# A change to a kernel

A Trainium2 kernel in raw Bass. Each change is traced through the code before it is run; then its result is given, and at the end why.

## The inputs

From the reference program:

~~~python
kernel_name = 'mk_flamingo_gated_d2_seqx_r8_5a8bd6'
~~~

The reference program's inputs, by name, type and shape:

~~~text
x: float32 [2, 512, 128]
ctx_512: float32 [2, 77, 64]
g_xattn: float32 [2]
g_ffn: float32 [2]
L0_xattn_Wq: float32 [128, 1024]
L0_xattn_Wk: float32 [64, 1024]
L0_xattn_Wv: float32 [64, 1024]
L0_xattn_Wo: float32 [1024, 128]
L0_xattn_bo: float32 [128]
L0_ffn_w_gate: float32 [512, 128]
L0_ffn_w_up: float32 [512, 128]
L0_ffn_w_down: float32 [128, 512]
L1_xattn_ln1_g: float32 [128]
L1_xattn_ln1_b: float32 [128]
L1_xattn_ln2_g: float32 [128]
L1_xattn_ln2_b: float32 [128]
L1_xattn_a1_wq: float32 [16, 128, 32]
L1_xattn_a1_wk: float32 [16, 128, 32]
L1_xattn_a1_wv: float32 [16, 128, 32]
L1_xattn_a1_li1_w: float32 [512, 128]
L1_xattn_a1_li1_b: float32 [128]
L1_xattn_a1_lnx_g: float32 [128]
L1_xattn_a1_lnx_b: float32 [128]
L1_xattn_a1_lny_g: float32 [128]
L1_xattn_a1_lny_b: float32 [128]
L1_xattn_a1_ln3_g: float32 [128]
L1_xattn_a1_ln3_b: float32 [128]
L1_xattn_a1_li2_w: float32 [128, 512]
L1_xattn_a1_li2_b: float32 [512]
L1_xattn_a1_li3_w: float32 [512, 128]
L1_xattn_a1_li3_b: float32 [128]
L1_xattn_a2_wq: float32 [16, 128, 32]
L1_xattn_a2_wk: float32 [16, 64, 32]
L1_xattn_a2_wv: float32 [16, 64, 32]
L1_xattn_a2_li1_w: float32 [512, 128]
L1_xattn_a2_li1_b: float32 [128]
L1_xattn_a2_lnx_g: float32 [128]
L1_xattn_a2_lnx_b: float32 [128]
L1_xattn_a2_lny_g: float32 [64]
L1_xattn_a2_lny_b: float32 [64]
L1_xattn_a2_ln3_g: float32 [128]
L1_xattn_a2_ln3_b: float32 [128]
L1_xattn_a2_li2_w: float32 [128, 512]
L1_xattn_a2_li2_b: float32 [512]
L1_xattn_a2_li3_w: float32 [512, 128]
L1_xattn_a2_li3_b: float32 [128]
L1_ffn_Wr: float32 [8, 128]
L1_ffn_W1: float32 [8, 128, 512]
L1_ffn_b1: float32 [8, 512]
L1_ffn_W2: float32 [8, 512, 128]
L1_ffn_b2: float32 [8, 128]
~~~

## The kernel

This version passes the check below. Parts that the changes do not touch are left out, as marked.

~~~python
from contextlib import ExitStack
import numpy as np
import concourse.bass as bass
import concourse.mybir as mybir
from concourse.alu_op_type import AluOpType as ALU
F32 = mybir.dt.float32
F32R = mybir.dt.float32r
BF16 = mybir.dt.bfloat16
ACT = mybir.ActivationFunctionType
AX = mybir.AxisListType
P = 128
NB = 2
NT = 4
TOK = NT * P
M = 77
CD = 64
H = 16
HS = 80
NCH = H * HS // P
HID = 512
NF = HID // P
D0 = 64
D1 = 32
HG = P // D1
NG = H // HG
NSTEP = NG * NB
EPS = 1e-5
MAGIC = 1.5 * 2.0 ** 23
PT_SLOTS = 6
ROWS = ["bo", "ln1_g", "ln1_b", "a1_li1_b", "a1_li3_b", "ln2_g", "ln2_b", "a2_li1_b", "a2_li3_b", "b2"]
COLS = ["a1_lnx_g", "a1_lnx_b", "a1_lny_g", "a1_lny_b", "a1_ln3_g", "a1_ln3_b", "a1_li2_b",
        "a2_lnx_g", "a2_lnx_b", "a2_lny_g", "a2_lny_b", "a2_ln3_g", "a2_ln3_b", "a2_li2_b", "f1_b1"]
COL_WIDTH = {c: NF if c in ("a1_li2_b", "a2_li2_b", "f1_b1") else 1 for c in COLS}
COL_AT = {c: sum(COL_WIDTH[x] for x in COLS[:n]) for n, c in enumerate(COLS)}
NCOL = sum(COL_WIDTH.values())
NROW = len(ROWS) * P + 4
LN_SITES = ["x", "f0", "outer", "ln1", "a1", "a1f", "ln2", "a2", "a2f", "f1"]
LN_TRANSPOSED = ["x", "a1", "a1f", "a2", "a2f", "f1"]
FFNS = ["a1f", "a2f", "f1"]
CROSS = ["l0", "a2"]
def build(nc, x, ctx_in, w64, w128, wf0, wa1, wa2, wa2kv, wf1, rows, cols, out):
    with ExitStack() as st:
        def sb(name, shape, dt=F32):
            return st.enter_context(nc.sbuf_tensor(name, shape, dt))
        def sem(name):
            return st.enter_context(nc.semaphore(name))
# ... lines 47 to 50 left out
        x1 = sb("x1", [P, NB, NT, P])
        xb = sb("xb", [P, NB, NT, P])
        xo = sb("xo", [P, NB, NT, P])
# ... lines 54 to 62 left out
        FK = at["FK"].rearrange("p (b n) -> p b n", b=NB)
        FV = at["FV"].rearrange("p (b n) -> p b n", b=NB)
        VO = at["VO"].rearrange("p (b k c) -> p b k c", b=NB, k=NCH)
# ... lines 66 to 68 left out
        PT = arena[:, 0:PT_SLOTS * NT * TOK].rearrange("p (s j n) -> p s j n", s=PT_SLOTS, j=NT)
# ... lines 70 to 73 left out
        V = early[:, :].rearrange("p (t n) -> p t n", t=NB * NT)
# ... lines 75 to 87 left out
        wf1_sb = sb("wf1_sb", [P, 2 * HID + 8])
        rows_sb = sb("rows_sb", [P, NROW])
        cols_sb = sb("cols_sb", [P, NCOL])
        halves = {k: sb(k, [P, TOK], F32R) for k in ("qh", "ql", "kh", "kl")}
        Qs = sb("Qs", [P, 2, HG, TOK], F32R)
        Ks = sb("Ks", [P, 2, HG, TOK], F32R)
        ident = sb("ident", [P, P])
        identb = sb("identb", [P, P], BF16)
        ones = sb("ones", [P, P])
# ... lines 97 to 111 left out
        hmx, hinv = sb("hmx", [P, NB, NT]), sb("hinv", [P, NB, NT])
        nmx, den, rden = sb("nmx", [P, 4, 8]), sb("den", [P, 4, 8]), sb("rden", [P, 4, 8])
        nm1, den1 = sb("nm1", [P, 8, NT]), sb("den1", [P, 8, NT])
        rd1 = sb("rd1", [P, HG, NT])
        rdx = xn[:, 0, :, :].rearrange("p t (h d) -> p t h d", d=D1)
        RT = xn[:, 1, :, :].rearrange("p t n -> p (t n)")
        lg, le = sb("lg", [P, NB, NT, 8]), sb("le", [P, NB, NT, 8])
        lmx, lsum, pg = sb("lmx", [P, NB, NT]), sb("lsum", [P, NB, NT]), sb("pg", [P, NB, NT])
        ps = st.enter_context(nc.psum_tensor("ps", [P, 8, TOK], F32))
        BANKS = {"S0": (0, 2), "S1": (2, 4), "T0": (4, 5), "T1": (5, 6), "A": (6, 7), "B": (7, 8)}
        def bank(res, k=0):
            return ps[:, BANKS[res][0] + k, :]
        def pair(res):
            return ps[:, BANKS[res][0]:BANKS[res][1], :]
        def bank16(res):
            return bank(res).bitcast(BF16)
# ... lines 128 to 134 left out
        dve_step = sem("dve_step")
# ... lines 136 to 151 left out
        f0_done = sem("f0_done")
        hi_ready = sem("hi_ready")
        lo_ready = sem("lo_ready")
        stack_q, stack_k = sem("stack_q"), sem("stack_k")
        V_act, V_dve = sem("V_act"), sem("V_dve")
        nm1_ready, exp1_done, masked = sem("nm1_ready"), sem("exp1_done"), sem("masked")
        pt_act, pt_dve, pv1_done = sem("pt_act"), sem("pt_dve"), sem("pv1_done")
        rd1_ready, rdx_ready, RT_ready, OT_ready = (sem("rd1_ready"), sem("rdx_ready"), sem("RT_ready"),
                                                    sem("OT_ready"))
        gelu_done = sem("gelu_done")
        logits_ready, lexp_done = sem("logits_ready"), sem("lexp_done")
        out_ready, stored = sem("out_ready"), sem("stored")
# ... lines 164 to 166 left out
        where, filled_when, read_when = {}, {}, {}
        def claim(pe, res, key, read_by=None, filled_by=None):
            if res in last:
                pe.wait_ge(*last[res])
            if read_by is None:
                frees[res] += 1
                read_by = (bank_free[res], frees[res])
            if filled_by is None:
                fulls[res] += 1
                filled_by = (bank_full[res], fulls[res])
            where[key], filled_when[key], read_when[key], last[res] = res, filled_by, read_by, read_by
        def filled(ins, key):
            return ins.then_inc(filled_when[key][0], 1)
        def await_bank(eng, key):
            eng.wait_ge(*filled_when[key])
            return where[key]
        def release(ins, key):
            return ins.then_inc(read_when[key][0], 1)
        def nth(site, b):
            return LN_SITES.index(site) * NB + b + 1
        def nthT(site, b):
            return LN_TRANSPOSED.index(site) * NB + b + 1
        def col(name, k=0, n=P):
            return cols_sb[0:n, COL_AT[name] + k:COL_AT[name] + k + 1]
        def row(name):
            n = ROWS.index(name) * P
            return rows_sb[:, n:n + P]
        def row4(name):
            return row(name).unsqueeze(1).to_broadcast([P, NT, P])
        def out_bank(site, b):
            return "AB"[(b + (site == "li1")) % 2]
        FOLD = {
# ... lines 199 to 207 left out
        def proj_groups(site):
            n = FOLD[site]["n"]
            return [range(k, min(k + 3, n)) for k in range(0, n, 3)]
        def fold_groups(site):
            return [(p, ks) for p in range(FOLD[site]["per"]) for ks in proj_groups(site)]
        VO_GROUPS = [range(k, min(k + 4, NCH)) for k in range(0, NCH, 4)]
        n_proj = {s: len(proj_groups(s)) for s in CROSS}
        n_fold = {s: len(fold_groups(s)) for s in CROSS}
        def proj_before(site, kv):
            return sum(2 * n_proj[s] for s in CROSS[:CROSS.index(site)]) + kv * n_proj[site]
        def fold_before(site, kv):
            return sum(2 * n_fold[s] for s in CROSS[:CROSS.index(site)]) + kv * n_fold[site]
        FFN_W = {
# ... lines 221 to 224 left out
        NU = NB * NT * 2
        PIECES = [[(0, 0), (0, 1), (0, 2), (0, 3)], [(1, 1), (1, 2), (1, 3)], [(2, 2), (3, 2), (2, 3), (3, 3)]]
        NHB = NB * H
        def head(n):
            k = n // HG
            return k, k % NB, k // NB, n % HG
        @block.tensor
        def _(pe):
            def transposes(key, res, src, n, width=P, parts=P):
                for t in range(n):
                    m = pe.transpose(bank(res)[0:width, t * parts:(t + 1) * parts], src(t), ident[0:parts, 0:parts])
                filled(m, key)
            def ln_transposes(site, b):
                pe.wait_ge(xn_ready, nth(site, b))
                res = "AB"[b]
                claim(pe, res, ("ln", site, b), read_by=(ynT_ready, b + 1) if site == "a1" else
                      (xnT_ready, nthT(site, b)))
                transposes(("ln", site, b), res, lambda t: xn[:, b, t, :], NT)
            def ctx_transposes(name, src):
                claim(pe, "T0", name, read_by=(ctxT_ready, 1 + (name == "ctxnT")))
                for b in range(NB):
                    m = pe.transpose(bank("T0")[0:CD, b * M:(b + 1) * M], src[:, b, :], ident[0:M, 0:M])
                filled(m, name)
# ... lines 248 to 334 left out
            def ffn_down(site, b):
                w2 = FFN_W[site][1]
                pe.wait_ge(gelu_done, FFNS.index(site) * NB + b + 1)
                res = out_bank(site, b)
                claim(pe, res, ("out", site, b))
                for t in range(NT):
                    for k in range(NF):
                        m = pe.matmul(bank(res)[:, t * P:(t + 1) * P], hid[:, b, k, t * P:(t + 1) * P],
                                      w2[:, k * P:(k + 1) * P], start=(k == 0), stop=(k == NF - 1))
                filled(m, ("out", site, b))
# ... lines 345 to 394 left out
            ln_transposes("a1", 0)
            ln_transposes("a1", 1)
            pe.wait_ge(loaded["wa1"], 16)
            def project(k, which):
                b, g = k % NB, k // NB
                if which == "q":
                    pe.wait_ge(xnT_ready, nthT("a1", b))
                else:
                    pe.wait_ge(ynT_ready, b + 1)
                w, src = (wa1_sb[:, 0, :], xnT) if which == "q" else (wa1_sb[:, 1, :], ynT)
                claim(pe, "B", (which, k), read_by=(lo_ready, 2 * k + 1 + (which == "k")))
                filled(pe.matmul(bank("B"), w[:, g * P:(g + 1) * P], src[:, b, :], start=True, stop=True),
                       (which, k))
            def scores(n, u):
                k, b, g, j = head(n)
                res = f"S{u}"
                claim(pe, res, ("s1", n, u), read_by=(exp1_done, NT * n + 2 * u + 2))
                for q in range(2):
                    i = 2 * u + q
                    m = pe.matmul(bank(res, q), Qs[:, k % 2, j, i * P:(i + 1) * P], Ks[:, k % 2, j, :],
                                  start=True, stop=True)
                filled(m, ("s1", n, u))
            def p_transposes(n, piece):
                res = f"T{(3 * n + piece) % 2}"
                blocks = PIECES[piece]
                pe.wait_ge(masked, NT * n + max(i for i, _ in blocks) + 1)
                claim(pe, res, ("p1", n, piece),
                      read_by=((pt_dve, 2 * n + 1), (pt_act, n + 1), (pt_dve, 2 * n + 2))[piece])
                transposes(("p1", n, piece), res,
                           lambda q: pring[:, n % 2, blocks[q][0], blocks[q][1] * P:(blocks[q][1] + 1) * P],
                           len(blocks))
            def values(k):
                b, g = k % NB, k // NB
                n1 = HG * (k + 1)
                pe.wait_ge(pt_act, n1)
                pe.wait_ge(pt_dve, 2 * n1)
                claim(pe, "A", ("o1", k), read_by=(OT_ready, k + 1), filled_by=(pv1_done, k + 1))
                for jb in reversed(range(NT)):
                    width = (jb + 1) * P
                    for h in range(HG):
                        slot = (HG * k + h) % PT_SLOTS
                        m = pe.matmul(bank("A")[h * D1:(h + 1) * D1, 0:width],
                                      V[:, b * NT + jb, (g * HG + h) * D1:(g * HG + h + 1) * D1],
                                      PT[:, slot, jb, 0:width], start=(jb == NT - 1), stop=(jb == 0))
                filled(m, ("o1", k))
                pe.wait_ge(rdx_ready, k + 1)
                claim(pe, "B", ("rt", k), read_by=(RT_ready, k + 1))
                transposes(("rt", k), "B", lambda t: rdx[:, t, :, :].rearrange("p h d -> p (h d)"), NT)
            project(0, "q")
            project(0, "k")
            for t in range(NB * NT):
                b = t // NT
                pe.wait_ge(ynT_ready, b + 1)
                claim(pe, f"T{t % 2}", ("v", t), read_by=((V_act, V_dve)[t % 2], t // 2 + 1))
                filled(pe.matmul(bank(f"T{t % 2}"), ynT[:, b, t % NT * P:(t % NT + 1) * P], wa1_sb[:, 2, :],
                                 start=True, stop=True), ("v", t))
            for n in range(NHB + 2):
                if n < NHB:
                    k = n // HG
                    if n % HG == 0:
                        pe.wait_ge(stack_q, 16 * 16 * (k + 1))
                        pe.wait_ge(stack_k, 16 * 16 * (k + 1))
                    scores(n, 0)
                if n >= 2 and (n - 2) % HG == HG - 1:
                    if n - 2 == HG - 1:
                        pe.wait_ge(V_act, NB * NT // 2)
                        pe.wait_ge(V_dve, NB * NT // 2)
                    values((n - 2) // HG)
                if 1 <= n <= NHB:
                    p_transposes(n - 1, 0)
                    p_transposes(n - 1, 1)
                if n < NHB:
                    scores(n, 1)
                if 1 <= n <= NHB:
                    p_transposes(n - 1, 2)
                if n < NHB and k + 1 < NSTEP and n % HG < 2:
                    project(k + 1, "qk"[n % HG])
            def li1(b):
                pe.wait_ge(OT_ready, NSTEP - 1 + b)
                res = out_bank("li1", b)
                claim(pe, res, ("out", "li1", b))
                for t in range(NT):
                    for g in range(NG):
                        m = pe.matmul(bank(res)[:, t * P:(t + 1) * P], hid[:, b, g, t * P:(t + 1) * P],
                                      wa1_sb[:, 3, g * P:(g + 1) * P], start=(g == 0), stop=(g == NG - 1))
                filled(m, ("out", "li1", b))
# ... lines 481 to 511 left out
        def _(sp):
            sp.dma_start(ctx_sb[:, :, :], ctx_in).then_inc(loaded["ctx"], 16)
            sp.dma_start(r[:, :, :, :], x).then_inc(loaded["x"], 16)
            sp.dma_start(early[0:CD, 2048:4096], w64).then_inc(loaded["w64"], 16)
            sp.dma_start(early[:, 0:2048], w128).then_inc(loaded["w128"], 16)
            sp.dma_start(rows_sb[:, :], rows.to_broadcast([P, NROW])).then_inc(loaded["rows"], 16)
            sp.dma_start(cols_sb[:, :], cols).then_inc(loaded["cols"], 16)
            sp.dma_start(wf0_sb, wf0).then_inc(loaded["wf0"], 16)
            sp.dma_start(wa1_sb[:, :, :], wa1).then_inc(loaded["wa1"], 16)
            sp.dma_start(wa2kv_sb[:, :, :], wa2kv).then_inc(loaded["wa2kv"], 16)
            sp.dma_start(wa2_sb[:, :, :], wa2).then_inc(loaded["wa2"], 16)
            sp.dma_start(wf1_sb[:, :], wf1).then_inc(loaded["wf1"], 16)
            for k in range(NSTEP):
                for name, stack, halves_of, done in (("q", Qs, "hhll", stack_q), ("k", Ks, "hlhl", stack_k)):
                    sp.wait_ge(lo_ready, 2 * k + (1 if name == "q" else 2))
                    if k >= 2 and name == "q":
                        await_bank(sp, ("s1", HG * (k - 1) - 1, 1))
                    for j in range(HG):
                        for c in range(4):
                            src = halves[name + halves_of[c]]
                            sp.dma_start(stack[c * D1:(c + 1) * D1, k % 2, j, :].bitcast(F32),
                                         src[j * D1:(j + 1) * D1, :].bitcast(F32)).then_inc(done, 16)
            for b in range(NB):
                sp.wait_ge(out_ready, b + 1)
                sp.dma_start(out[:, b, :, :], xo[:, b, :, :]).then_inc(stored, 16)
            sp.wait_ge(stored, 16 * NB)
        @block.gpsimd
        def _(pool):
            pool.memset(ident[:, :], 0.0).then_inc(pool_step, 1)
            pool.memset(ones[:, :], 1.0).then_inc(pool_consts, 1)
            pool.memset(minus_half[:, :], -0.5).then_inc(pool_consts, 1)
            pool.wait_ge(pool_step, 1)
            pool.affine_select(out=ident[:, :], in_=ident[:, :], compare_op=ALU.not_equal, fill=1.0, base=0,
                               pattern=[[-1, P]], channel_multiplier=1).then_inc(pool_consts, 1)
            pool.wait_ge(pool_consts, 3)
            pool.tensor_copy(identb[:, :], ident[:, :]).then_inc(pool_consts, 2)
            def zero_pads():
                for f in (FK, FV):
                    for b in range(NB):
                        pads = f[:, b, :].rearrange("p (h s) -> p h s", s=HS)[:, :, M:HS]
                        pool.memset(pads, 0.0).then_inc(pads_zero, 1)
                for s in range(2):
                    pads = Pc[:, s, :].rearrange("p (h s) -> p h s", s=HS)[:, :, M:HS]
                    pool.memset(pads, 0.0).then_inc(pads_zero, 1)
            def power(site):
                for b in range(NB):
                    pool.wait_ge(var_ready, nth(site, b))
                    pool.tensor_tensor(rstd[:, b, :], var[:, b, :], minus_half[:, :], ALU.pow).then_inc(rstd_ready, 1)
            zero_pads()
            power("x")
            pool.wait_ge(cvar_ready, 1)
            pool.tensor_tensor(crstd[:, :], cvar[:, :], minus_half[0:M, 0:NB], ALU.pow).then_inc(crstd_ready, 1)
            for site in ("f0", "outer", "ln1", "a1"):
                power(site)
            def repeat_sums(k):
                pool.wait_ge(rd1_ready, k + 1)
                pool.tensor_copy(rdx[:, :, :, :],
                                 rd1[:, :, :].rearrange("p h t -> p t h").unsqueeze(3)
                                 .to_broadcast([P, NT, HG, D1])).then_inc(rdx_ready, 1)
            for n in range(NHB):
                for i in range(NT):
                    pool.wait_ge(exp1_done, NT * n + i + 1)
                    blk = pring[:, n % 2, i, i * P:(i + 1) * P]
                    pool.affine_select(out=blk, in_=blk, compare_op=ALU.is_gt, fill=0.0, base=0,
                                       pattern=[[1, P]], channel_multiplier=-1).then_inc(masked, 1)
                if n and n % HG == 0:
                    repeat_sums(n // HG - 1)
            repeat_sums(NSTEP - 1)
            pool.wait_ge(pv1_done, NSTEP)
            zero_pads()
            for site in ("a1f", "ln2", "a2", "a2f", "f1"):
                power(site)
        @block.scalar
        def _(act):
            steps = [0]
            def settle(ins):
                steps[0] += 1
                ins.then_inc(act_step, 1)
                act.wait_ge(act_step, steps[0])
            def ln_evac(site, b, names=None, dst=None, last=True):
                key = ("ln", site, b)
                res = await_bank(act, key)
                dst = xnT if dst is None else dst
                if names:
                    ins = act.activation(dst[:, b, :], bank(res), ACT.Identity, bias=col(names[1]),
                                         scale=col(names[0]))
                else:
                    ins = act.activation(dst[:, b, :], bank(res), ACT.Copy)
                if last:
                    release(ins, key)
                else:
                    ins.then_inc(xnT_ready, 1)
            def fold(site):
                f = FOLD[site]
                for kv in range(2):
                    for n, ks in enumerate(proj_groups(site)):
                        key = ("proj", site, kv, n)
                        res = await_bank(act, key)
                        if kv == 1 and n == 0:
                            await_bank(act, ("fold", site, 0, n_fold[site] - 1))
                        ins = act.activation(pr[:, ks[0]:ks[-1] + 1, :].rearrange("p k n -> p (k n)"),
                                             bank(res)[:, 0:len(ks) * NB * M], ACT.Copy)
                        release(ins, key)
            def cross(site):
# ... lines 616 to 618 left out
                for i in range(NU + 1):
# ... lines 620 to 629 left out
                    if i >= 1:
# ... lines 631 to 634 left out
                        key = ("pt", site, j, "T0")
                        await_bank(act, key)
                        c0 = j % 2 * 5 + 2
                        ins = act.activation(PTc[:, j // 2 % 2, c0:c0 + 3, :].rearrange("p k n -> p (k n)"),
                                             bank("T0")[:, 0:3 * P], ACT.Copy)
                        release(ins, key)
            def gelu(site, b):
                for k in range(NF):
                    key = ("up", site, b, k // 2)
                    res = await_bank(act, key)
                    ins = act.activation(hid[:, b, k, :], bank(res, k % 2), ACT.Gelu, bias=col(FFN_W[site][2], k))
                    if k % 2:
                        release(ins, key)
            act.wait_ge(loaded["rows"], 16)
            act.activation(tg[:, :], rows_sb[:, len(ROWS) * P:NROW], ACT.Tanh).then_inc(gates_ready, 1)
            await_bank(act, "ctxT")
            release(act.activation(ctxT[:, :], bank("T0")[0:CD, 0:NB * M], ACT.Copy), "ctxT")
            ln_evac("x", 0)
# ... lines 653 to 655 left out
            for b in range(NB):
                await_bank(act, ("xq", b))
                release(act.activation(xqT[:, b, :], bank16("T0")[:, 0:TOK], ACT.Copy),
                        ("xq", b))
            for n in range(NB * NT + 2):
                if n < NB * NT:
                    b, t = n // NT, n % NT
                    act.wait_ge(dg_ready, b + 1)
                    res = await_bank(act, ("gu", n))
                    if n >= 2:
                        act.wait_ge(hround_ready, n - 1)
                    act.activation(sg[:, n % 2, :], bank(res, 0), ACT.Silu,
                                   scale=dg[:, b, t:t + 1]).then_inc(silu_ready, 1)
                if 1 <= n <= NB * NT:
                    j = n - 1
                    act.wait_ge(hround_ready, j + 1)
                    if j >= 2:
                        await_bank(act, ("hq", j - 2))
                    act.activation(hqb[:, j % 2, :], hq_f[:, j % 2, :], ACT.Copy, bias=-MAGIC).then_inc(hq_ready, 1)
            for b in range(NB):
                ln_evac("a1", b, ("a1_lnx_g", "a1_lnx_b"), last=False)
                ln_evac("a1", b, ("a1_lny_g", "a1_lny_b"), dst=ynT)
            def high_half(k, which):
                if k:
                    act.wait_ge(stack_q if which == "q" else stack_k, 16 * 16 * k)
                await_bank(act, (which, k))
                act.activation(halves[which + "h"][:, :], bank("B"), ACT.Copy,
                               scale=float(D1) ** -0.5 if which == "q" else 1.0).then_inc(hi_ready, 1)
            def sums_across(k):
                await_bank(act, ("rt", k))
                release(act.activation(RT[:, :], bank("B"), ACT.Copy), ("rt", k))
            high_half(0, "q")
            high_half(0, "k")
            for t in range(NB * NT):
                if t % 2 == 0:
                    key = ("v", t)
                    res = await_bank(act, key)
                    release(act.activation(V[:, t, :], bank(res), ACT.Copy), key)
            for n in range(NHB + 1):
                for u in range(2):
                    if n < NHB:
                        act.wait_ge(nm1_ready, 2 * n + u + 1)
                        res = where[("s1", n, u)]
                        for q in range(2):
                            i = 2 * u + q
                            ins = act.activation(pring[:, n % 2, i, :], bank(res, q), ACT.Exp,
                                                 bias=nm1[:, n % 8, i:i + 1], accum_out=den1[:, n % 8, i:i + 1])
                            ins.then_inc(exp1_done, 1)
                    if u == 0 and n >= 1:
                        key = ("p1", n - 1, 1)
                        res = await_bank(act, key)
                        if n - 1 >= PT_SLOTS:
                            act.wait_ge(pv1_done, (n - 1 - PT_SLOTS) // HG + 1)
                        ins = act.activation(PT[:, (n - 1) % PT_SLOTS, 1:NT, P:2 * P],
                                             bank(res)[:, 0:3 * P].rearrange("p (j n) -> p j n", j=3), ACT.Copy)
                        release(ins, key)
                k = n // HG
                if n > HG and n % HG == 1:
                    sums_across(k - 1)
                if n < NHB and k + 1 < NSTEP and n % HG < 2:
                    high_half(k + 1, "qk"[n % HG])
            sums_across(NSTEP - 1)
            await_bank(act, "ctxnT")
            release(act.activation(ctxnT[:, :], bank("T0")[0:CD, 0:NB * M], ACT.Identity,
                                   bias=col("a2_lny_b", n=CD), scale=col("a2_lny_g", n=CD)),
# ... lines 721 to 742 left out
        def _(dve):
            steps = [0]
            def did(ins):
                steps[0] += 1
                ins.then_inc(dve_step, 1)
                return ins
            freed = []
            def read_out(ins, key):
                freed.append(read_when[key])
                release(ins, key)
            def settle():
                dve.wait_ge(dve_step, steps[0])
                while freed:
                    dve.wait_ge(*freed.pop(0))
            def ln_stats(site, b, src):
                for t in range(NT):
                    did(dve.bn_stats(stats[:, b, t, :], src[:, b, t, :]))
                settle()
                for t in range(NT):
                    did(dve.bn_aggr(mv[:, b, t, :], stats[:, b, t, :]))
                settle()
                dve.tensor_scalar(var[:, b, :], mv[:, b, :, 1], EPS, None, ALU.add).then_inc(var_ready, 1)
# ... lines 765 to 780 left out
            def ln(site, src, affine=None, dst=None):
                for b in range(NB):
                    ln_stats(site, b, src)
                for b in range(NB):
                    ln_norm(site, b, src, affine, dst)
# ... lines 786 to 795 left out
                            ins = dve.tensor_scalar(dst, src[:, :, b, :], f["scale"] if kv == 0 else 1.0, None,
                                                    ALU.mult)
# ... lines 798 to 833 left out
            def out4(site, b):
                key = ("out", site, b)
                return bank(await_bank(dve, key)).rearrange("p (t n) -> p t n", t=NT), key
# ... lines 837 to 899 left out
            for n in range(NB * NT + 1):
                if n < NB * NT:
                    b, t = n // NT, n % NT
                    h = hh_[:, n % 2, :]
                    await_bank(dve, ("gu", n))
                    dve.wait_ge(silu_ready, n + 1)
                    res = where[("gu", n)]
# ... lines 907 to 923 left out
                if n >= 1:
                    j = n - 1
                    if j >= 2:
                        dve.wait_ge(f0_done, j - 1)
                    res = await_bank(dve, ("hq", j))
                    release(dve.tensor_copy(hqT[:, j % 2, :], bank16(res)[:, 0:HID]), ("hq", j))
            for b in range(NB):
# ... lines 931 to 942 left out
            ln("outer", r)
            ln("ln1", xn, ("ln1_g", "ln1_b"), x1)
            ln("a1", x1)
            def low_half(k, which):
                scale = float(D1) ** -0.5 if which == "q" else 1.0
                dve.wait_ge(hi_ready, 2 * k + (1 if which == "q" else 2))
                if k:
                    dve.wait_ge(stack_q if which == "q" else stack_k, 16 * 16 * k)
                await_bank(dve, (which, k))
                ins = dve.scalar_tensor_tensor(halves[which + "l"][:, :], bank("B"), scale,
                                               halves[which + "h"][:, :].bitcast(F32), ALU.mult, ALU.subtract)
                release(ins, (which, k))
            low_half(0, "q")
            low_half(0, "k")
            for t in range(NB * NT):
                if t % 2:
                    key = ("v", t)
                    res = await_bank(dve, key)
                    release(dve.tensor_copy(V[:, t, :], bank(res)), key)
            for b in range(NB):
                did(dve.tensor_tensor(xb[:, b, :, :], x1[:, b, :, :], row4("a1_li1_b"), ALU.add))
            def pt_copy(n, piece):
                key = ("p1", n, piece)
                res = await_bank(dve, key)
                if n >= PT_SLOTS:
                    dve.wait_ge(pv1_done, (n - PT_SLOTS) // HG + 1)
                slot = n % PT_SLOTS
                if piece == 0:
                    dst, src = PT[:, slot, :, 0:P], bank(res).rearrange("p (j n) -> p j n", j=NT)
                else:
                    dst, src = PT[:, slot, 2:4, 2 * P:4 * P], bank(res).rearrange("p (j n) -> p j n", j=2)
                release(dve.tensor_copy(dst, src), key)
            def normalise(k):
                b, g = k % NB, k // NB
                dve.wait_ge(RT_ready, k + 1)
                await_bank(dve, ("o1", k))
                release(dve.tensor_tensor(hid[:, b, g, :], bank("A"), RT[:, :], ALU.mult),
                        ("o1", k))
            for n in range(NHB + 1):
                for u in range(2):
                    if n < NHB:
                        res = await_bank(dve, ("s1", n, u))
                        dve.tensor_reduce(nm1[:, n % 8, 2 * u:2 * u + 2], pair(res), AX.X, ALU.max,
                                          negate=True).then_inc(nm1_ready, 1)
                    if n >= 1:
                        pt_copy(n - 1, 2 * u)
                k = n // HG
                if n >= 1 and n % HG == 0:
                    dve.wait_ge(exp1_done, NT * n)
                    j0 = HG * (k - 1) % 8
                    dve.reciprocal(rd1[:, :, :], den1[:, j0:j0 + HG, :]).then_inc(rd1_ready, 1)
                if n > HG and n % HG == 1:
                    normalise(k - 1)
                if n < NHB and k + 1 < NSTEP and n % HG < 2:
                    low_half(k + 1, "qk"[n % HG])
            normalise(NSTEP - 1)
            for b in (0, 1):
                src, key = out4("li1", b)
                read_out((dve.tensor_tensor(xo[:, b, :, :], src, xb[:, b, :, :], ALU.add)), key)
# ... lines 1002 to 1040 left out
            for b in range(NB):
                await_bank(dve, ("logits", b))
                src = bank("T0")[:, 0:NT * 8].rearrange("p (t e) -> p t e", e=8)
                did(dve.tensor_reduce(lmx[:, b, :], src, AX.X, ALU.max))
# ... lines 1045 to 1065 left out
def kernel(**inp):
# ... lines 1067 to 1069 left out
    E = 7
    def chunks(w):
        return w.reshape(-1, P, w.shape[1]).transpose(1, 0, 2)
    def heads(w):
        return w.transpose(1, 0, 2).reshape(w.shape[1], -1)
    def tall(v):
        v = v if v.size % P == 0 else np.concatenate([v, np.zeros(P - v.size, v.dtype)])
        return v.reshape(-1, P).T
# ... lines 1078 to 1103 left out
    for name, v in data.items():
        arrays["in_" + name] = np.ascontiguousarray(v)
        args[name] = nc.dram_tensor("in_" + name, v.shape, mybir.dt.from_np(v.dtype), kind="ExternalInput").ap()
    args["out"] = nc.dram_tensor("out_0", (P, NB, NT, P), F32, kind="ExternalOutput").ap()
# ... lines 1108 to 1111 left out
~~~

## The check

Each version is built for the chip and then run in the instruction-level simulator with its race detector on. The run must end, and the outputs must be finite and agree with the reference within bounds. A version can fail by a data race, a semaphore race, a deadlock, NaN or inf, wrong values, a read of memory that it has not written, or a refusal by the build. The simulator fills memory that was never written with NaN and refuses most reads of bytes that still belong to an earlier tile.

## Change 1, to the kernel above

~~~diff
--- before.py
+++ after.py
@@ -88,9 +88,11 @@
         wf1_sb = sb("wf1_sb", [P, 2 * HID + 8])
         rows_sb = sb("rows_sb", [P, NROW])
         cols_sb = sb("cols_sb", [P, NCOL])
-        halves = {k: sb(k, [P, TOK], F32R) for k in ("qh", "ql", "kh", "kl")}
-        Qs = sb("Qs", [P, 2, HG, TOK], F32R)
-        Ks = sb("Ks", [P, 2, HG, TOK], F32R)
+        halves = {k: sb(k, [P, NB, TOK], F32R) for k in ("qh", "ql")}
+        for k, place in (("kh", xo), ("kl", xb)):
+            halves[k] = place[:, :, :, :].rearrange("p b t n -> p b (t n)").bitcast(F32R)
+        Qs = sb("Qs", [P, HG, NB, TOK], F32R)
+        Ks = sb("Ks", [P, HG, NB, TOK], F32R)
         ident = sb("ident", [P, P])
         identb = sb("identb", [P, P], BF16)
         ones = sb("ones", [P, P])
@@ -112,7 +114,6 @@
         hmx, hinv = sb("hmx", [P, NB, NT]), sb("hinv", [P, NB, NT])
         nmx, den, rden = sb("nmx", [P, 4, 8]), sb("den", [P, 4, 8]), sb("rden", [P, 4, 8])
         nm1, den1 = sb("nm1", [P, 8, NT]), sb("den1", [P, 8, NT])
-        rd1 = sb("rd1", [P, HG, NT])
         rdx = xn[:, 0, :, :].rearrange("p t (h d) -> p t h d", d=D1)
         RT = xn[:, 1, :, :].rearrange("p t n -> p (t n)")
         lg, le = sb("lg", [P, NB, NT, 8]), sb("le", [P, NB, NT, 8])
@@ -152,12 +153,11 @@
         f0_done = sem("f0_done")
         hi_ready = sem("hi_ready")
         lo_ready = sem("lo_ready")
-        stack_q, stack_k = sem("stack_q"), sem("stack_k")
+        stack_q, stack_k = [sem(f"stack_q{j}") for j in range(HG)], [sem(f"stack_k{j}") for j in range(HG)]
         V_act, V_dve = sem("V_act"), sem("V_dve")
         nm1_ready, exp1_done, masked = sem("nm1_ready"), sem("exp1_done"), sem("masked")
         pt_act, pt_dve, pv1_done = sem("pt_act"), sem("pt_dve"), sem("pv1_done")
-        rd1_ready, rdx_ready, RT_ready, OT_ready = (sem("rd1_ready"), sem("rdx_ready"), sem("RT_ready"),
-                                                    sem("OT_ready"))
+        rdx_ready, RT_ready, OT_ready = sem("rdx_ready"), sem("RT_ready"), sem("OT_ready")
         gelu_done = sem("gelu_done")
         logits_ready, lexp_done = sem("logits_ready"), sem("lexp_done")
         out_ready, stored = sem("out_ready"), sem("stored")
@@ -225,6 +225,12 @@
         NU = NB * NT * 2
         PIECES = [[(0, 0), (0, 1), (0, 2), (0, 3)], [(1, 1), (1, 2), (1, 3)], [(2, 2), (3, 2), (2, 3), (3, 3)]]
         NHB = NB * H
+        def projection(m):
+            return "qqkk"[m % 4], m % 2, m // 4
+        def halves_free(eng, m):
+            if m >= 4:
+                for stacked in stack_q if projection(m)[0] == "q" else stack_k:
+                    eng.wait_ge(stacked, 16 * 4 * (m // 4))
         def head(n):
             k = n // HG
             return k, k % NB, k // NB, n % HG
@@ -395,80 +401,94 @@
             ln_transposes("a1", 0)
             ln_transposes("a1", 1)
             pe.wait_ge(loaded["wa1"], 16)
-            def project(k, which):
-                b, g = k % NB, k // NB
+            def project(m):
+                which, b, g = projection(m)
                 if which == "q":
                     pe.wait_ge(xnT_ready, nthT("a1", b))
                 else:
                     pe.wait_ge(ynT_ready, b + 1)
                 w, src = (wa1_sb[:, 0, :], xnT) if which == "q" else (wa1_sb[:, 1, :], ynT)
-                claim(pe, "B", (which, k), read_by=(lo_ready, 2 * k + 1 + (which == "k")))
-                filled(pe.matmul(bank("B"), w[:, g * P:(g + 1) * P], src[:, b, :], start=True, stop=True),
-                       (which, k))
+                res = ("B", "A", "S0", "S1")[m] if m < 4 else "B"
+                claim(pe, res, ("qk", m), read_by=(lo_ready, m + 1))
+                filled(pe.matmul(bank(res), w[:, g * P:(g + 1) * P], src[:, b, :], start=True, stop=True), ("qk", m))
             def scores(n, u):
                 k, b, g, j = head(n)
                 res = f"S{u}"
                 claim(pe, res, ("s1", n, u), read_by=(exp1_done, NT * n + 2 * u + 2))
                 for q in range(2):
                     i = 2 * u + q
-                    m = pe.matmul(bank(res, q), Qs[:, k % 2, j, i * P:(i + 1) * P], Ks[:, k % 2, j, :],
+                    m = pe.matmul(bank(res, q), Qs[:, j, b, i * P:(i + 1) * P], Ks[:, j, b, :],
                                   start=True, stop=True)
                 filled(m, ("s1", n, u))
+            turn = [0]
+            def next_T():
+                turn[0] += 1
+                return f"T{turn[0] % 2}"
             def p_transposes(n, piece):
-                res = f"T{(3 * n + piece) % 2}"
+                res = next_T()
                 blocks = PIECES[piece]
                 pe.wait_ge(masked, NT * n + max(i for i, _ in blocks) + 1)
                 claim(pe, res, ("p1", n, piece),
-                      read_by=((pt_dve, 2 * n + 1), (pt_act, n + 1), (pt_dve, 2 * n + 2))[piece])
+                      read_by=((pt_act, n + 1), (pt_dve, 2 * n + 1), (pt_dve, 2 * n + 2))[piece])
                 transposes(("p1", n, piece), res,
                            lambda q: pring[:, n % 2, blocks[q][0], blocks[q][1] * P:(blocks[q][1] + 1) * P],
                            len(blocks))
-            def values(k):
+            def values(k, key_blocks):
                 b, g = k % NB, k // NB
-                n1 = HG * (k + 1)
-                pe.wait_ge(pt_act, n1)
-                pe.wait_ge(pt_dve, 2 * n1)
-                claim(pe, "A", ("o1", k), read_by=(OT_ready, k + 1), filled_by=(pv1_done, k + 1))
-                for jb in reversed(range(NT)):
+                if NT - 1 in key_blocks:
+                    n1 = HG * (k + 1)
+                    pe.wait_ge(pt_act, n1)
+                    pe.wait_ge(pt_dve, 2 * n1)
+                    claim(pe, "A", ("o1", k), read_by=(OT_ready, k + 1), filled_by=(pv1_done, k + 1))
+                for jb in key_blocks:
                     width = (jb + 1) * P
                     for h in range(HG):
                         slot = (HG * k + h) % PT_SLOTS
                         m = pe.matmul(bank("A")[h * D1:(h + 1) * D1, 0:width],
                                       V[:, b * NT + jb, (g * HG + h) * D1:(g * HG + h + 1) * D1],
                                       PT[:, slot, jb, 0:width], start=(jb == NT - 1), stop=(jb == 0))
-                filled(m, ("o1", k))
+                if 0 in key_blocks:
+                    filled(m, ("o1", k))
+            def sums_transposes(k):
                 pe.wait_ge(rdx_ready, k + 1)
-                claim(pe, "B", ("rt", k), read_by=(RT_ready, k + 1))
-                transposes(("rt", k), "B", lambda t: rdx[:, t, :, :].rearrange("p h d -> p (h d)"), NT)
-            project(0, "q")
-            project(0, "k")
+                res = next_T()
+                claim(pe, res, ("rt", k), read_by=(RT_ready, k + 1))
+                transposes(("rt", k), res, lambda t: rdx[:, t, :, :].rearrange("p h d -> p (h d)"), NT)
+            for m in range(4):
+                project(m)
             for t in range(NB * NT):
                 b = t // NT
                 pe.wait_ge(ynT_ready, b + 1)
                 claim(pe, f"T{t % 2}", ("v", t), read_by=((V_act, V_dve)[t % 2], t // 2 + 1))
                 filled(pe.matmul(bank(f"T{t % 2}"), ynT[:, b, t % NT * P:(t % NT + 1) * P], wa1_sb[:, 2, :],
                                  start=True, stop=True), ("v", t))
-            for n in range(NHB + 2):
+            pe.wait_ge(V_act, NB * NT // 2)
+            pe.wait_ge(V_dve, NB * NT // 2)
+            for n in range(NHB + 3):
+                k = (n - 1) // HG - 1
                 if n < NHB:
-                    k = n // HG
-                    if n % HG == 0:
-                        pe.wait_ge(stack_q, 16 * 16 * (k + 1))
-                        pe.wait_ge(stack_k, 16 * 16 * (k + 1))
+                    if n % (NB * HG) < HG:
+                        pe.wait_ge(stack_q[n % HG], 16 * 4 * (n // (NB * HG) + 1))
+                        pe.wait_ge(stack_k[n % HG], 16 * 4 * (n // (NB * HG) + 1))
                     scores(n, 0)
-                if n >= 2 and (n - 2) % HG == HG - 1:
-                    if n - 2 == HG - 1:
-                        pe.wait_ge(V_act, NB * NT // 2)
-                        pe.wait_ge(V_dve, NB * NT // 2)
-                    values((n - 2) // HG)
+                if n >= HG and n % HG == 1:
+                    values(k, (3,))
+                if n >= HG and n % HG == 2:
+                    values(k, (1, 0))
                 if 1 <= n <= NHB:
                     p_transposes(n - 1, 0)
                     p_transposes(n - 1, 1)
                 if n < NHB:
                     scores(n, 1)
+                if n >= HG and n % HG == 1:
+                    values(k, (2,))
+                if n >= HG and n % HG == 2:
+                    sums_transposes(k)
                 if 1 <= n <= NHB:
                     p_transposes(n - 1, 2)
-                if n < NHB and k + 1 < NSTEP and n % HG < 2:
-                    project(k + 1, "qk"[n % HG])
+                g, e = n // (NB * HG) + 1, n % (NB * HG) - 1
+                if g < NG and 0 <= e < 4:
+                    project(4 * g + e)
             def li1(b):
                 pe.wait_ge(OT_ready, NSTEP - 1 + b)
                 res = out_bank("li1", b)
@@ -521,16 +541,16 @@
             sp.dma_start(wa2kv_sb[:, :, :], wa2kv).then_inc(loaded["wa2kv"], 16)
             sp.dma_start(wa2_sb[:, :, :], wa2).then_inc(loaded["wa2"], 16)
             sp.dma_start(wf1_sb[:, :], wf1).then_inc(loaded["wf1"], 16)
-            for k in range(NSTEP):
-                for name, stack, halves_of, done in (("q", Qs, "hhll", stack_q), ("k", Ks, "hlhl", stack_k)):
-                    sp.wait_ge(lo_ready, 2 * k + (1 if name == "q" else 2))
-                    if k >= 2 and name == "q":
-                        await_bank(sp, ("s1", HG * (k - 1) - 1, 1))
-                    for j in range(HG):
+            for g in range(NG):
+                for j in range(HG):
+                    if g:
+                        await_bank(sp, ("s1", NB * HG * (g - 1) + HG + j, 1))
+                    for name, stack, halves_of, done in (("q", Qs, "hhll", stack_q), ("k", Ks, "hlhl", stack_k)):
+                        sp.wait_ge(lo_ready, 4 * g + (2 if name == "q" else 4))
                         for c in range(4):
                             src = halves[name + halves_of[c]]
-                            sp.dma_start(stack[c * D1:(c + 1) * D1, k % 2, j, :].bitcast(F32),
-                                         src[j * D1:(j + 1) * D1, :].bitcast(F32)).then_inc(done, 16)
+                            sp.dma_start(stack[c * D1:(c + 1) * D1, j, :, :].bitcast(F32),
+                                         src[j * D1:(j + 1) * D1, :, :].bitcast(F32)).then_inc(done[j], 16)
             for b in range(NB):
                 sp.wait_ge(out_ready, b + 1)
                 sp.dma_start(out[:, b, :, :], xo[:, b, :, :]).then_inc(stored, 16)
@@ -563,20 +583,12 @@
             pool.tensor_tensor(crstd[:, :], cvar[:, :], minus_half[0:M, 0:NB], ALU.pow).then_inc(crstd_ready, 1)
             for site in ("f0", "outer", "ln1", "a1"):
                 power(site)
-            def repeat_sums(k):
-                pool.wait_ge(rd1_ready, k + 1)
-                pool.tensor_copy(rdx[:, :, :, :],
-                                 rd1[:, :, :].rearrange("p h t -> p t h").unsqueeze(3)
-                                 .to_broadcast([P, NT, HG, D1])).then_inc(rdx_ready, 1)
             for n in range(NHB):
                 for i in range(NT):
                     pool.wait_ge(exp1_done, NT * n + i + 1)
                     blk = pring[:, n % 2, i, i * P:(i + 1) * P]
                     pool.affine_select(out=blk, in_=blk, compare_op=ALU.is_gt, fill=0.0, base=0,
                                        pattern=[[1, P]], channel_multiplier=-1).then_inc(masked, 1)
-                if n and n % HG == 0:
-                    repeat_sums(n // HG - 1)
-            repeat_sums(NSTEP - 1)
             pool.wait_ge(pv1_done, NSTEP)
             zero_pads()
             for site in ("a1f", "ln2", "a2", "a2f", "f1"):
@@ -675,23 +687,23 @@
             for b in range(NB):
                 ln_evac("a1", b, ("a1_lnx_g", "a1_lnx_b"), last=False)
                 ln_evac("a1", b, ("a1_lny_g", "a1_lny_b"), dst=ynT)
-            def high_half(k, which):
-                if k:
-                    act.wait_ge(stack_q if which == "q" else stack_k, 16 * 16 * k)
-                await_bank(act, (which, k))
-                act.activation(halves[which + "h"][:, :], bank("B"), ACT.Copy,
+            def high_half(m):
+                which, b, g = projection(m)
+                halves_free(act, m)
+                res = await_bank(act, ("qk", m))
+                act.activation(halves[which + "h"][:, b, :], bank(res), ACT.Copy,
                                scale=float(D1) ** -0.5 if which == "q" else 1.0).then_inc(hi_ready, 1)
             def sums_across(k):
-                await_bank(act, ("rt", k))
-                release(act.activation(RT[:, :], bank("B"), ACT.Copy), ("rt", k))
-            high_half(0, "q")
-            high_half(0, "k")
+                res = await_bank(act, ("rt", k))
+                release(act.activation(RT[:, :], bank(res), ACT.Copy), ("rt", k))
+            for m in range(4):
+                high_half(m)
             for t in range(NB * NT):
                 if t % 2 == 0:
                     key = ("v", t)
                     res = await_bank(act, key)
                     release(act.activation(V[:, t, :], bank(res), ACT.Copy), key)
-            for n in range(NHB + 1):
+            for n in range(NHB + 4):
                 for u in range(2):
                     if n < NHB:
                         act.wait_ge(nm1_ready, 2 * n + u + 1)
@@ -701,20 +713,19 @@
                             ins = act.activation(pring[:, n % 2, i, :], bank(res, q), ACT.Exp,
                                                  bias=nm1[:, n % 8, i:i + 1], accum_out=den1[:, n % 8, i:i + 1])
                             ins.then_inc(exp1_done, 1)
-                    if u == 0 and n >= 1:
-                        key = ("p1", n - 1, 1)
+                    if u == 0 and 1 <= n <= NHB:
+                        key = ("p1", n - 1, 0)
                         res = await_bank(act, key)
                         if n - 1 >= PT_SLOTS:
                             act.wait_ge(pv1_done, (n - 1 - PT_SLOTS) // HG + 1)
-                        ins = act.activation(PT[:, (n - 1) % PT_SLOTS, 1:NT, P:2 * P],
-                                             bank(res)[:, 0:3 * P].rearrange("p (j n) -> p j n", j=3), ACT.Copy)
+                        ins = act.activation(PT[:, (n - 1) % PT_SLOTS, :, 0:P],
+                                             bank(res).rearrange("p (j n) -> p j n", j=NT), ACT.Copy)
                         release(ins, key)
-                k = n // HG
-                if n > HG and n % HG == 1:
-                    sums_across(k - 1)
-                if n < NHB and k + 1 < NSTEP and n % HG < 2:
-                    high_half(k + 1, "qk"[n % HG])
-            sums_across(NSTEP - 1)
+                if n > HG and n % HG == 2:
+                    sums_across(n // HG - 1)
+                g, e = n // (NB * HG) + 1, n % (NB * HG) - 2
+                if g < NG and 0 <= e < 4:
+                    high_half(4 * g + e)
             await_bank(act, "ctxnT")
             release(act.activation(ctxnT[:, :], bank("T0")[0:CD, 0:NB * M], ACT.Identity,
                                    bias=col("a2_lny_b", n=CD), scale=col("a2_lny_g", n=CD)),
@@ -943,59 +954,63 @@
             ln("outer", r)
             ln("ln1", xn, ("ln1_g", "ln1_b"), x1)
             ln("a1", x1)
-            def low_half(k, which):
+            def low_half(m):
+                which, b, g = projection(m)
                 scale = float(D1) ** -0.5 if which == "q" else 1.0
-                dve.wait_ge(hi_ready, 2 * k + (1 if which == "q" else 2))
-                if k:
-                    dve.wait_ge(stack_q if which == "q" else stack_k, 16 * 16 * k)
-                await_bank(dve, (which, k))
-                ins = dve.scalar_tensor_tensor(halves[which + "l"][:, :], bank("B"), scale,
-                                               halves[which + "h"][:, :].bitcast(F32), ALU.mult, ALU.subtract)
-                release(ins, (which, k))
-            low_half(0, "q")
-            low_half(0, "k")
+                dve.wait_ge(hi_ready, m + 1)
+                halves_free(dve, m)
+                res = await_bank(dve, ("qk", m))
+                ins = dve.scalar_tensor_tensor(halves[which + "l"][:, b, :], bank(res), scale,
+                                               halves[which + "h"][:, b, :].bitcast(F32), ALU.mult, ALU.subtract)
+                release(ins, ("qk", m))
+            for m in range(4):
+                low_half(m)
             for t in range(NB * NT):
                 if t % 2:
                     key = ("v", t)
                     res = await_bank(dve, key)
                     release(dve.tensor_copy(V[:, t, :], bank(res)), key)
-            for b in range(NB):
-                did(dve.tensor_tensor(xb[:, b, :, :], x1[:, b, :, :], row4("a1_li1_b"), ALU.add))
             def pt_copy(n, piece):
                 key = ("p1", n, piece)
                 res = await_bank(dve, key)
                 if n >= PT_SLOTS:
                     dve.wait_ge(pv1_done, (n - PT_SLOTS) // HG + 1)
                 slot = n % PT_SLOTS
-                if piece == 0:
-                    dst, src = PT[:, slot, :, 0:P], bank(res).rearrange("p (j n) -> p j n", j=NT)
+                if piece == 1:
+                    dst, src = PT[:, slot, 1:NT, P:2 * P], bank(res)[:, 0:3 * P].rearrange("p (j n) -> p j n", j=3)
                 else:
                     dst, src = PT[:, slot, 2:4, 2 * P:4 * P], bank(res).rearrange("p (j n) -> p j n", j=2)
                 release(dve.tensor_copy(dst, src), key)
+            def inverse_sums(k):
+                dve.wait_ge(exp1_done, NT * HG * (k + 1))
+                j0 = HG * k % 8
+                dve.reciprocal(rdx[:, :, :, :], den1[:, j0:j0 + HG, :].rearrange("p h t -> p t h").unsqueeze(3)
+                               .to_broadcast([P, NT, HG, D1])).then_inc(rdx_ready, 1)
             def normalise(k):
                 b, g = k % NB, k // NB
                 dve.wait_ge(RT_ready, k + 1)
                 await_bank(dve, ("o1", k))
                 release(dve.tensor_tensor(hid[:, b, g, :], bank("A"), RT[:, :], ALU.mult),
                         ("o1", k))
-            for n in range(NHB + 1):
+            for n in range(NHB + 4):
                 for u in range(2):
                     if n < NHB:
                         res = await_bank(dve, ("s1", n, u))
                         dve.tensor_reduce(nm1[:, n % 8, 2 * u:2 * u + 2], pair(res), AX.X, ALU.max,
                                           negate=True).then_inc(nm1_ready, 1)
-                    if n >= 1:
-                        pt_copy(n - 1, 2 * u)
-                k = n // HG
-                if n >= 1 and n % HG == 0:
-                    dve.wait_ge(exp1_done, NT * n)
-                    j0 = HG * (k - 1) % 8
-                    dve.reciprocal(rd1[:, :, :], den1[:, j0:j0 + HG, :]).then_inc(rd1_ready, 1)
-                if n > HG and n % HG == 1:
-                    normalise(k - 1)
-                if n < NHB and k + 1 < NSTEP and n % HG < 2:
-                    low_half(k + 1, "qk"[n % HG])
-            normalise(NSTEP - 1)
+                    if 1 <= n <= NHB:
+                        pt_copy(n - 1, 1 + u)
+                if n >= 1 and n % HG == 0 and n <= NHB:
+                    inverse_sums(n // HG - 1)
+                if n > HG and n % HG == 3:
+                    normalise(n // HG - 1)
+                g, e = n // (NB * HG) + 1, n % (NB * HG) - 2
+                if g < NG and 0 <= e < 4:
+                    low_half(4 * g + e)
+            for stacked in stack_k:
+                dve.wait_ge(stacked, 16 * 4 * NG)
+            for b in range(NB):
+                did(dve.tensor_tensor(xb[:, b, :, :], x1[:, b, :, :], row4("a1_li1_b"), ALU.add))
             for b in (0, 1):
                 src, key = out4("li1", b)
                 read_out((dve.tensor_tensor(xo[:, b, :, :], src, xb[:, b, :, :], ALU.add)), key)
~~~

### Trace

1. The hunks in order.
   - `halves`: qh and ql grow to [P, NB, TOK]. kh becomes a view of `xo`, kl a view of `xb`. `Qs`/`Ks` become [P, HG, NB, TOK], the same total size.
   - `rd1`, `rd1_ready` and the Pool `repeat_sums` go away.
   - `stack_q`/`stack_k` become four semaphores each, one per head j.
   - `projection(m)` and `halves_free` are new.
   - PE: four starting projections in B, A, S0, S1. `next_T` alternates T1/T0. `values` is split by key block, and the sums' transposes move from B to a T bank.
   - SP: DMAs go per (g, j) and carry both batches.
   - ACT takes piece 0 of the transposes, DVE takes pieces 1 and 2. Loops run to NHB + 4.
   - DVE: `inverse_sums` writes `rdx` directly. The `xb` bias add moves from before the loop to after it.

2. Space. qh and ql add 2 x 2048 bytes per partition, kh and kl give back 2 x 2048, and rd1 is removed. There is no growth.

3. Projections. m = 0..3 are q0, q1, k0, k1 for g = 0. Each claim has `read_by=(lo_ready, m + 1)`, and DVE runs `low_half` in m order. `scores(0,0)` claims S0 and waits for lo_ready 3, `scores(0,1)` for 4. `values(0,(3,))` claims A and waits for 2, and `project(4)` claims B and waits for 1. The DVE read follows ACT's through `dve.wait_ge(hi_ready, m + 1)`, so one wait covers both readers.

4. Can the stacks be overwritten early? For g = 1, j = 0, SP waits for `("s1", 4, 1)`. Qs[:, 0] is used by heads 0 and 4, and PE completes matmuls in order. For j = 3 it waits for head 7. Last group, g = 3, j = 3: head 23. Every overwritten slot has had its last reader.

5. Stack semaphores. Each (j, name, g) gets 4 DMAs, 64 counts. PE waits for 64(g + 1) at n % 8 < 4. The DMAs of g + 1 on the same semaphore follow scores that already waited for all 64(g + 1). Partial counts of two groups therefore cannot mix. `halves_free` for m = 4 waits for 64 on all four, and for m = 12 for 192, so the halves are not rewritten under a DMA.

6. Does the projection pipeline lock? PE projects m = 4..7 at the ends of n = 1..4, and ACT and DVE split them at the ends of n = 2..5. `project(5)` at n = 2 needs lo_ready 5, from DVE's n = 2, which needs only scores and transposes PE issued earlier. SP's j = 0 DMAs need lo_ready 8, from DVE at n = 5. PE needs stack_q[0] at 128 only at n = 8. At n = 25 and above, g is at least 4 = NG, so nothing more is projected. No cycle appears.

7. T banks. At n = 6: p(5,0) in a, p(5,1) in b, rt(0) in a after pt_act 6, p(5,2) in b after pt_dve 11. At n = 7, p(6,0) in a waits for RT_ready 1. ACT's `sums_across(0)` sits in its n = 6, after exps whose scores(6,1) PE issued before rt(0). The chain advances.

8. values and PT. At n = 5, k = 4 // 4 - 1 = 0; at n = 6, k = 0; at n = 33 and 34, k = 7. Head 6 reuses slot 0 and its copies wait for pv1_done 1, filled at PE's n = 6, before p(6,·) at n = 7. Head 10 in slot 4 waits for 2, filled at n = 10. Key block 3 starts the accumulation over all 512 columns of each quadrant and block 0 stops it. Nothing else claims A between. Piece 0 fills columns 0:P of all j, piece 1 fills P:2P of j = 1..3, and piece 2 the rest, so every read slice has been written.

9. `rdx` and `den1`. `inverse_sums(k)` runs at n = 4k + 4 after `exp1_done` 16(k + 1). The previous `rdx` reader, rt(k - 1), is covered because `normalise(k - 1)` at n = 4k + 3 waited for RT_ready k. `RT` is rewritten after rt(k), which follows `values(k)` and its claim on OT_ready k. The input has a step of 0 in its last dimension and three free dimensions, as the removed Pool copy had. Reciprocal runs on VectorE from SBUF, so the operand is legal.

10. `xo` and `xb` as halves. The stacking DMAs read them until stack_k reaches 256. The new loop `dve.wait_ge(stacked, 16 * 4 * NG)` = 256 for each j comes before the writes of `xb` and of `xo`. That closes the write-after-read. Any earlier use of these two tensors lies in omitted lines and is not guessed at.

11. The moved `xb` add and its neighbours. DVE now issues, in order:
   - `did(dve.tensor_tensor(xb[:, b, :, :], x1[:, b, :, :], ...))` for b = 0 and 1;
   - `out4("li1", 0)`, a wait on the bank's full semaphore;
   - `dve.tensor_tensor(xo[:, b, :, :], src, xb[:, b, :, :], ALU.add)`.

   Is the read of `xb` ordered after its write? `did` increments `dve_step`, but only `settle()` waits for it, and no `settle()` stands between. Before the change the add stood ahead of the head loop. There the waits on exp1_done, RT_ready and others, which depend on later DVE increments, put a completed chain between write and read.

12. Could the bank wait supply the order by another path? `li1(0)` waits for OT_ready 7 and `li1(1)` for OT_ready 8. Those come from `normalise(6)` and `normalise(7)`, both issued before the `xb` adds. The claims for li1 on A and B go through OT_ready and lo_ready, also earlier. The stack_k waits precede the adds. So no semaphore that DVE waits for after the add depends on the add's completion.

13. Does FIFO on DVE suffice? The Trainium skill's VectorE page says the drain between operations does not make a same-engine read-after-write safe, and that a semaphore or one intervening DVE operation removed the observed staleness. Here one operation does intervene in each case: the b = 1 add before the read of xb[:, 0], and the first xo add before the read of xb[:, 1]. Silicon may thus give right values, but that measurement is no semaphore order. In the kernel, `ln_stats` calls `settle()` between four bn_stats and four bn_aggr, although three operations separate each pair. That shows the discipline this code applies to same-engine data.

14. Weighing. The stacks, halves, T banks, PT slots and sums close on their waits, and no deadlock or semaphore mix was found. The open place is the write of `xb` followed by its read on DVE with no `dve_step` wait, on every schedule. The values would probably be right, so a race report is the likely first failure. The forecast is a data race on `xb`, with some doubt over whether the detector accepts the queue's order.

Verdict before the run: it fails with a data race (chance of passing: 22 in 100).

### Result

The version failed with a data race.

~~~text
RaceCondition: Single-core race (core 0)
READ(xb) without proper synchronization with prior op WRITE(xb) which is DVE instruction #520, but this READ is only synchronized with DVE instructions through #518.
Prior Instruction I-4800 : DVE TensorTensor wait:S[stack_k3]>=256 out=[dt.float32@xb_set:[[1024, 128], [1, 512]]] in=[dt.float32@x1_set:[[1024, 128], [1, 512]], dt.float32@rows_sb_set+384:[[1284, 128], [0, 4], [1, 128]]] op=AluOpType.add  update:S[dve_step]++1
Current Instruction I-4803 : DVE TensorTensor wait:S[full_B]>=16 out=[dt.float32@xo_set:[[1024, 128], [1, 512]]] in=[dt.float32@ps_set+3584:[[4096, 128], [1, 512]], dt.float32@xb_set:[[1024, 128], [1, 512]]] op=AluOpType.add  update:S[free_B]++1
~~~

## Trying a fix

Step 11 found this: I-4800, DVE #520, is the `b = 0` add into `xb`, and I-4803 reads it after `full_B` 16, synchronized only through #518. A `settle()` between the two loops must supply the missing `dve_step` wait; it also covers the `b = 1` half.

~~~diff
--- before.py
+++ after.py
@@ -1012,4 +1012,5 @@
             for b in range(NB):
                 did(dve.tensor_tensor(xb[:, b, :, :], x1[:, b, :, :], row4("a1_li1_b"), ALU.add))
+            settle()
             for b in (0, 1):
                 src, key = out4("li1", b)
~~~

`settle()` waits for `dve_step` to reach the count that includes both `xb` adds, so both `xo` adds read completed writes. All counted increments come from earlier DVE instructions, and any wait left in `freed` belongs to a read already issued, so no cycle arises. No semaphore target or space changes. The remaining risk is a second fault that this race hid, in the left-out later uses of `xo`, `xb` or the banks. Chance of passing: 88 in 100.

The patched version passed the check.

The run confirms that one `settle()` between the two loops is enough for this check and that no further fault showed in the simulator; the patched version was not run on a chip. It cures the fault and keeps the whole change. The single wait covers both `xb` adds, so the first `xo` add also waits for the b = 1 half, which it does not read.

## Why change 1 failed

The rule that decides the case is that order within the VectorE queue does not protect a read after a write; it comes from the message and from the VectorE page that step 13 names. Before the change, the same add stood ahead of the head loop, where later DVE increments fed the chain that reached li1's bank.

Chip harm is unsettled: in that page's measured cases one intervening DVE operation removed the staleness, and one stands here.

The trace in hindsight. Steps 11 and 12 decided it. Recounted: OT_ready 7 and 8, `stack_k` at 256, the slots, and the one intervening operation in step 13 all hold. Step 12 left out a later chain: `sums_transposes(7)` waits for `rdx_ready` 8 from `inverse_sums(7)` ahead of `li1(0)` in PE order. It still ends before the add, with `normalise(7)` between them. The result settles step 14's doubt: the detector does not accept DVE queue order. Step 6 says that DVE's n = 2 needs only scores and transposes; that is not so, since `low_half(4)` there also waits for `project(4)`, `hi_ready` 5 and 64 on each `stack_q`. PE issued that projection at n = 1 and the DMAs need only `lo_ready` up to 4, so its finding of no cycle stands. Step 10 left earlier uses of `xo` and `xb` to omitted lines; the patched version passing shows no simulator fault there.

To carry over. When a VectorE write or a later VectorE read of the same bytes is moved, check that a semaphore wait between them still depends on the write's completion; a wait that merely stands between them, as the one on `full_B` does here, is not enough. The waits passed on the old way may have been the only ordering.
